# A change to a kernel

A Trainium2 kernel in raw Bass. Each change is traced through the code before it is run; then its result is given, and at the end why.

## The inputs

From the reference program:

~~~python
kernel_name = 'mk_recurrent_d1_jaxref_r4_5c5fb3'
~~~

The reference program's inputs, by name, type and shape:

~~~text
L0_attn_x: float32 [32, 512, 256]
L0_attn_x_proj_w: float32 [64, 256]
L0_attn_dt_proj_w: float32 [256, 32]
L0_attn_dt_proj_b: float32 [256]
L0_attn_A_log: float32 [256, 16]
L0_attn_D: float32 [256]
L0_attn_x_proj_b_w: float32 [64, 256]
L0_attn_dt_proj_b_w: float32 [256, 32]
L0_attn_dt_proj_b_b: float32 [256]
L0_attn_A_b_log: float32 [256, 16]
L0_attn_D_b: float32 [256]
L0_ffn_Wp1: float32 [256, 128]
L0_ffn_bp1: float32 [128]
L0_ffn_Wp2: float32 [128, 8]
L0_ffn_bp2: float32 [8]
L0_ffn_W1: float32 [8, 256, 512]
L0_ffn_b1: float32 [8, 512]
L0_ffn_W2: float32 [8, 512, 256]
L0_ffn_b2: float32 [8, 256]
L0_ffn_Wo: float32 [256, 256]
L0_ffn_bo: float32 [256]
~~~

## The kernel

This version passes the check below. Parts that the changes do not touch are left out, as marked.

~~~python
import concourse.bass as bass
from concourse import mybir
from contextlib import ExitStack
def mamba_moe_block(nc, x, xw_f, dtw_f, dtb_f, alog_f, d_f, xw_b, dtw_b, dtb_b, alog_b, d_b,
                    wp1, bp1, wp2, bp2, w1, b1, w2, b2, wo, bo,
                    w2o_dram, bias_dram, b_dram, out):
    f32, bf16, u32 = mybir.dt.float32, mybir.dt.bfloat16, mybir.dt.uint32
    f32r = mybir.dt.float32r
    ALU, ACT = mybir.AluOpType, mybir.ActivationFunctionType
    NB, T, D = x.shape
    P = 128
    DT = D // P
    C = T // P
    N = alog_f.shape[1]
    R = dtw_f.shape[1]
    NE, _, F = w1.shape
    FT = F // P
    STEPS = 2 * N
    UNITS = 13
    RING = 4
    DSLOTS = 2
    HSLOTS = 4
    BRING, CRING, C_AHEAD = 6, 5, 3
    TSLOTS, XSLOTS = 3, 3
    MEAN, SCALE, SHIFT, NORM = 0, 1, 3, 6
    TRANS, XNT, PROJECT, HIGH, LOW = (6, 7), (8, 9), (8, 9), 11, 12
    B_TURN, B_COPY = 11, 13
    EXPAND, ABS = (14, 15, 24, 25), (16, 17, 26, 27)
    EXP, LN, SQUARE, RATIO = (18, 27), (19, 28), (20, 29), (21, 30)
    LOG1P, STEPSIZE, DX, CUT = (26, 36), (27, 39), (28, 43), (29, 44)
    DX_TURN, DX_COPY = (28, 29, 44, 45), (30, 31, 46, 47)
    FFN_IN, HIDDEN, GELU = (16, 16, 18, 18, 20, 20, 22, 22), (18, 20, 22, 24), 31
    FFN_OUT, GATE = (31, 31, 32, 32, 34, 34, 35, 35), (35, 38)
    FFN_OUT_FIRST, GATE_FIRST = (33, 33, 34, 34, 36, 36, 37, 37), (36, 38)
    Y_OUT, Y_RESIDUAL = 1, 4
    SKIP = {0: ((0, 0), (2, 0)), 1: ((0, 1), (1, 0), (1, 1), (2, 1)), 4: ((3, 0), (3, 1))}
    TURNED, SCALED_AT, TURN_LEAD = (5, 6, 8, 9, 11, 13, 14, 15, 22, 24, 26, 28, 29, 30), (1, 2, 3, 4, 5, 7, 9, 10, 17, 19, 21, 23, 24, 25), 3
    POOL_B = [s for s in range(STEPS) if s not in TURNED]
    POOL_C, C_LAG, ADD_LAG = (2, 4, 5, 7, 9, 10, 11, 12, 16, 18, 20, 22, 24, 26, 27), 4, 2
    ON_DVE = [s for s in range(STEPS) if s not in POOL_C]
    NT, NBX, ND, NPC = len(TURNED), len(POOL_B), len(ON_DVE), len(POOL_C)
    ADDED = [s for i in range(STEPS + ADD_LAG) for s in ((i - ADD_LAG,) if i - ADD_LAG in POOL_C else ()) + ((i,) if i in ON_DVE else ())]
    FIRST_TURNED = [next(i for i, s in enumerate(TURNED) if s >= g * N) for g in range(2)]
    NO_CARRY, LEAST_RATE = 1e20, 1e-16
    AHEAD, AHEAD_NEXT = {5: 8, 14: 22, 15: 24, 16: 26, 23: 28, 26: 29, 27: 30}, {29: 5}
    EPS, FFN_SCALE = 1e-5, 0.3
    LN_SCALE, LN_SHIFT = 0.6110144853591919, 0.6499999761581421
    SQ_SCALE, SQ_SHIFT = 0.19103506207466125, -1.1882922649383545
    RATIO_SCALE, RATIO_SHIFT = -0.547777533531189, -0.11567272990942001
    ctx = ExitStack()
    with ctx:
        def sb(name, shape, dt=f32):
            return ctx.enter_context(nc.sbuf_tensor(name, shape, dt))
        def pb2(name, shape):
            return ctx.enter_context(nc.psum_tensor(name, shape, f32))
        def sem(name):
            return ctx.enter_context(nc.semaphore(name))
        ident = sb("ident", [P, P])
        selector = sb("selector", [P, 2 * N], f32r)
        ones_row = sb("ones_row", [1, P])
        eps = sb("eps", [P, 1])
        ln_shift = sb("ln_shift", [P, 1])
        sq_shift = sb("sq_shift", [P, 1])
        ratio_shift = sb("ratio_shift", [P, 1])
        wx = sb("wx", [P, DT, P])
        dtw_high = sb("dtw_high", [P, 2, DT, P], f32r)
        dtw_low = sb("dtw_low", [P, 2, DT, P], f32r)
        dtb = sb("dtb", [P, 2, DT])
        alog = sb("alog", [P, 2, DT, N])
        rate = sb("rate", [P, 2, DT, N])
        dskip = sb("dskip", [P, 2, DT])
        dsum = sb("dsum", [P, DT])
        dskip_diag = sb("dskip_diag", [P, DT, P])
        b2T = sb("b2T", [P, DT, NE])
        bias_part = sb("bias_part", [NE, 3, D], bf16)
        ones3 = sb("ones3", [3, P], bf16)
        xl_stats = sb("xl_stats", [NB, 6])
        xl_mv = sb("xl_mv", [NB, 2])
        xl_ln = sb("xl_ln", [NB, 1])
        xl_rs = sb("xl_rs", [NB, 1])
        xl_nwt = sb("xl_nwt", [NB, 2])
        xl_shift = sb("xl_shift", [NB, 1])
        xlT = sb("xlT", [P, DT, NB])
        bp1_sb = sb("bp1_sb", [P, 1])
        wp2_sb = sb("wp2_sb", [P, NE])
        bp2_row = sb("bp2_row", [1, NE])
        hA = sb("hA", [P, NB])
        lmax = sb("lmax", [NB, 8])
        lneg = sb("lneg", [NB, 1])
        lexp = sb("lexp", [NB, NE])
        lsum = sb("lsum", [NB, 1])
        lrec = sb("lrec", [NB, 1])
        probs = sb("probs", [NB, NE])
        pmax = sb("pmax", [NB, 8])
        pidx = sb("pidx", [NB, 8], u32)
        expert_row = sb("expert_row", [1, NB], u32)
        xin = sb("xin", [P, C, D])
        stats = sb("stats", [P, C, 6])
        mv = sb("mv", [P, C, 2])
        lnv = sb("lnv", [P, C])
        rs = sb("rs", [P, C])
        nvar = sb("nvar", [P, C])
        rsq = sb("rsq", [P, C])
        nwt = sb("nwt", [P, C])
        half_eps = sb("half_eps", [P, 1])
        shift = sb("shift", [P, C])
        xn = sb("xn", [P, C, D])
        xnT = sb("xnT", [P, 2, DT, T])
        high = sb("high", [P, T], f32r)
        low = sb("low", [P, T], f32r)
        dbc = sb("dbc", [P, 2, 2, T], f32r)
        ex = sb("ex", [P, 2, DT, T])
        lg = sb("lg", [P, DT, T])
        c_sb = sb("c_sb", [P, CRING, T])
        delta = sb("delta", [P, 3, DT, T])
        dx = sb("dx", [P, 2, DT, T])
        dxT = sb("dxT", [P, 2, C, D])
        btok = sb("btok", [P, 2, C, 2, N])
        dxb = sb("dxb", [P, XSLOTS, C, D])
        decay_sb = sb("decay_sb", [P, TSLOTS, DT, T])
        w1_sb = sb("w1_sb", [P, DT, F])
        w2o_sb = sb("w2o_sb", [P, FT, D])
# ... lines 123 to 126 left out
        projected = sb("projected", [P, T])
        b_sb = sb("b_sb", [P, BRING, T])
        bx = sb("bx", [P, RING, DT, T])
        hs = sb("hs", [P, HSLOTS, DT, T])
# ... lines 131 to 136 left out
        wo_sb = decay_sb[:, 1, 1, :].rearrange("p (k n) -> p k n", k=DT)
        bo_row, bias_rest, bias_rest2, bias_sum = dxb[0:1, 0, 0, :], dxb[0:NE, 0, 1, :], dxb[0:NE, 0, 2, :], dxb[0:NE, 0, 3, :]
        w2_in = (w2o_sb, xres)
        w2T_sb = [hc[:, a, :, :] for a in range(2)]
        w2T = [w2T_sb[a].rearrange("p a (j k f) -> p (a j) k f", k=DT, f=P) for a in range(2)]
        w2o_st = (og, zz)
        dps = [pb2("decay0", [P, DT, T]), pb2("decay1", [P, DT, T])]
        cps = pb2("c", [P, T])
        yps = pb2("y", [P, C, D])
        fps = pb2("front", [P, T])
        y_bank = [yps[:, 2 * h:2 * h + 2, :].rearrange("p c d -> p (c d)") for h in range(2)]
        w2T_ps, w2o_ps = y_bank, [[dps[a][:, h, :] for h in range(2)] for a in range(2)]
        router_ps, wx_ps, dtw_ps, bias_ps = cps, cps, fps, cps
        s_wload, s_rload, s_xl = sem("weights_loaded"), sem("router_loaded"), sem("last_tokens_loaded")
# ... lines 151 to 171 left out
        s_proj, s_bstored = sem("projected_copied"), sem("b_stored")
        s_bsb, s_bx = [sem(f"b_loaded{i}") for i in range(BRING)], sem("bx_done")
        s_decay, s_scan, s_cps, s_hc, s_red = (sem(n) for n in ("decay_done", "scan_done", "c_psum", "hc_done", "sum_states_done"))
        s_cut, s_diag, s_decay_sb = sem("delta_cut"), sem("skip_diagonal"), sem("decay_turned_done")
        s_csb, s_hcp = [sem(f"c_loaded{i}") for i in range(CRING)], sem("hc_pool_done")
        s_bturn, s_btok = sem("b_turned"), sem("b_tokens_copied")
        s_dxturn, s_dxT = sem("dx_turned"), sem("dx_tokens_copied")
        s_dxb, s_bxT = sem("dx_scaled"), sem("bx_turned")
        s_passed = sem("wait_passed")
        s_yg, s_out, s_store = sem("yg_done"), sem("out_done"), sem("stored")
        def wait(eng, s, value):
            if not isinstance(value, int) or value > 0:
                eng.wait_ge(s, value)
        def wait_alone(eng, s, value):
            if not isinstance(value, int) or value > 0:
                eng.wait_ge(s, value)
                eng.sem_inc(s_passed, 1)
        def on_dve(s):
            return sum(1 for v in ON_DVE if v < s)
        def on_pool(s):
            return sum(1 for v in POOL_C if v < s)
        def on_turn(s):
            return sum(1 for v in TURNED if v < s)
        def on_bx(s):
            return sum(1 for v in POOL_B if v < s)
        def added_through(row, s):
            if s < 0:
                row, s = row - 1, s + STEPS
            return row * STEPS + ADDED.index(s) + 1
        def rows(body):
            def run(eng):
                for row in range(NB):
                    body(row, row % 2, row == NB - 1)
            return run
# ... lines 206 to 211 left out
        def one(view, row):
            return view[row] if isinstance(row, int) else view[bass.ds(row, 1)].squeeze(0)
        block = ctx.enter_context(nc.Block())
        @block.sync
        def _(sp):
# ... lines 217 to 231 left out
            for g, (bias, al, dd) in enumerate(((dtb_f, alog_f, d_f), (dtb_b, alog_b, d_b))):
                sp.dma_start(dtb[:, g, :], bias.rearrange("(k p) -> p k", p=P), allow_slow_non_contiguous=True).then_inc(s_wload, 16)
                sp.dma_start(alog[:, g, :, :], al.rearrange("(k p) n -> p k n", p=P)).then_inc(s_wload, 16)
                sp.dma_start(dskip[:, g, :], dd.rearrange("(k p) -> p k", p=P), allow_slow_non_contiguous=True).then_inc(s_wload, 16)
            sp.dma_start(bo_row[:, :], bo.rearrange("(a n) -> a n", a=1)).then_inc(s_wload, 16)
            for k in range(DT):
                sp.dma_start(b2T[:, k, :], b2[:, k * P:(k + 1) * P].rearrange("e p -> p e"),
                             allow_slow_non_contiguous=True).then_inc(s_b2T, 16)
            def load_w2(e):
                sp.wait_ge(s_w2T, 2 * e - 2)
                sp.dma_start(w2_in[e % 2][:, :, :], w2_v[e]).then_inc(s_w2[e % 2], 16)
            def store_w2o(e):
                sp.wait_ge(s_w2oc, 2 * e + 2)
                sp.dma_start(w2o_v[e], w2o_st[e % 2][:, :, :]).then_inc(s_w2st[e % 2], 16)
            def expert_of(row):
                return sp.value_load(expert_row[0:1, row:row + 1], min_val=0, max_val=NE - 1)
            def load_w1(row, sel):
                sp.dma_start(w1_sb[:, :, :], one(w1_v, sel)).then_inc(s_w1, 16)
                sp.dma_start(b1_sb[:, :], one(b1_v, sel), allow_slow_non_contiguous=True).then_inc(s_w1, 16)
            def load_w2o(row, sel):
                sp.dma_start(w2o_sb[:, :, :], one(w2o_v, sel)).then_inc(s_w, 16)
                sp.dma_start(bias3[:, :], one(bias_dram, sel)).then_inc(s_w, 16)
            def load_expert(row):
                wait_alone(sp, s_pf, row * UNITS)
                wait_alone(sp, s_gelu, row)
                sel = expert_of(row)
                load_w1(row, sel)
                load_w2o(row, sel)
            def load_x(row):
                wait_alone(sp, s_xn, row * C)
                sp.dma_start(xin[:, :, :], one(x_rows, row)).then_inc(s_x, 16)
            def store(row):
                wait_alone(sp, s_out, row + 1)
                sp.dma_start(one(out_rows, row), og[:, :, :]).then_inc(s_store, 16)
            def load_residual(row):
                wait_alone(sp, s_out, row)
                sp.dma_start(xres[:, :, :], one(x_rows, row)).then_inc(s_xr, 16)
            def move_bc(row, par):
                wait_alone(sp, s_cps, (row - 1) * ND)
                wait_alone(sp, s_lo, row + 1)
                for g in range(2):
                    for a, part in enumerate((high, low)):
                        sp.dma_start(dbc[64 * a:64 * a + 64, par, g, :].bitcast(f32),
                                     part[64 * g:64 * g + 64, :].bitcast(f32)).then_inc(s_dbc, 16)
                wait_alone(sp, s_proj, row + 1)
                for g in range(2):
                    sp.dma_start(b_dram[par, g], projected[64 * g + R:64 * g + 64, :]).then_inc(s_bstored, 16)
            def load_b(row, par, j):
                wait_alone(sp, s_bx, row * NBX + j - BRING + 1)
                if j == 0:
                    wait_alone(sp, s_bstored, row * 32 + 32)
                g, n = POOL_B[j] // N, POOL_B[j] % N
                a = (row * NBX + j) % BRING
                sp.dma_start(b_sb[:, a, :], b_dram[par, g, n:n + 1, :].broadcast_to([P, T])).then_inc(s_bsb[a], 16)
            def load_c(row, par, i):
                wait_alone(sp, s_hcp, row * NPC + i - CRING + 1)
                if i < C_AHEAD:
                    wait_alone(sp, s_bstored, row * 32 + 32)
                g, n = POOL_C[i] // N, POOL_C[i] % N
                a = (row * NPC + i) % CRING
                sp.dma_start(c_sb[:, a, :], b_dram[par, g, N + n:N + n + 1, :].broadcast_to([P, T])).then_inc(s_csb[a], 16)
            load_w2(2)
# ... lines 294 to 298 left out
            store_w2o(1)
            for j in range(BRING - 1):
                load_b(0, 0, j)
            for j in range(C_AHEAD):
                load_c(0, 0, j)
            load_w2(5)
            store_w2o(2)
            sp.wait_ge(s_rv, 10)
            sp.dma_start(expert_row[:, :], pidx[:, 0:1], allow_slow_non_contiguous=True).then_inc(s_sel_row, 16)
            sp.wait_ge(s_sel_row, 16)
            load_w1(0, expert_of(0))
# ... lines 310 to 321 left out
            def body(row, par, last):
                first, second_last = isinstance(row, int) and row == 0, isinstance(row, int) and row == NB - 2
                for s in range(STEPS):
                    if s in POOL_B:
                        j = on_bx(s) + BRING - 1
                        if j < NBX:
                            load_b(row, par, j)
                        elif not last:
                            load_b(row + 1, 1 - par, j - NBX)
                    if s - C_LAG in POOL_C:
                        i = on_pool(s - C_LAG) + C_AHEAD
                        if i < NPC:
                            load_c(row, par, i)
# ... lines 335 to 350 left out
        def _(pool):
            nc.gpsimd.memset(dtw_raw[:, :, :, :], 0.0).then_inc(s_dtz, 1)
            nc.gpsimd.memset(ident[:, :], 0.0).then_inc(s_ident0, 1)
            nc.gpsimd.memset(ones_row[:, :], 1.0).then_inc(s_const, 1)
            nc.gpsimd.memset(eps[:, :], EPS).then_inc(s_const, 1)
# ... lines 356 to 360 left out
            pool.wait_ge(s_ident0, 1)
            nc.gpsimd.affine_select(out=ident[:, :], in_=ident[:, :], compare_op=ALU.not_equal, fill=1.0, base=0,
                                    pattern=[[-1, P]], channel_multiplier=1).then_inc(s_ident, 1)
            def step_x(row, par, g):
                pool.wait_ge(s_delta, row * 2 + g + 1)
                pool.wait_ge(s_xnT, row * 2 + 2)
                wait(pool, s_dxturn, (row - 1) * 2 * DT + g * DT + DT)
                nc.gpsimd.tensor_tensor(dx[:, g, :, :], delta[:, g * (1 + par), :, :], xnT[:, par, :, :], ALU.mult).then_inc(s_dx, 1)
            def cut(row, par, g):
                pool.wait_ge(s_dx, row * 2 + g + 1)
                later, edge = (1, 0) if g == 0 else (0, T - 1)
                nc.gpsimd.memset(delta[:, g * (1 + par), later, edge:edge + 1], NO_CARRY).then_inc(s_cut, 1)
            def log1p(row, g):
                pool.wait_ge(s_ratio, row * 2 + g + 1)
                nc.gpsimd.tensor_tensor(lg[:, :, :], lg[:, :, :], ex[:, g, :, :], ALU.mult).then_inc(s_log1p, 1)
            def step_size(row, par, g):
                pool.wait_ge(s_log1p, row * 2 + g + 1)
                pool.wait_ge(s_relu, row * 4 + 2 * g + 2)
                nc.gpsimd.tensor_tensor(delta[:, g * (1 + par), :, :], lg[:, :, :], delta[:, g * (1 + par), :, :], ALU.add).then_inc(s_delta, 1)
            def times_c(row, s):
                pool.wait_ge(s_scan, row * STEPS + s + 1)
                i = row * NPC + on_pool(s)
                pool.wait_ge(s_csb[i % CRING], i // CRING * 16 + 16)
                wait(pool, s_red, added_through(row, s - RING))
                nc.gpsimd.tensor_tensor(hc[:, s % RING, :, :], hs[:, s % HSLOTS, :, :],
                                        c_sb[:, i % CRING, :].unsqueeze(1).broadcast_to([P, DT, T]), ALU.mult).then_inc(s_hcp, 1)
            def times_b(row, s):
                g, i = s // N, row * NBX + on_bx(s)
                pool.wait_ge(s_bsb[i % BRING], i // BRING * 16 + 16)
                if s % N == 0:
                    pool.wait_ge(s_dx, row * 2 + g + 1)
                used = i - RING
                wait(pool, s_scan, used // NBX * STEPS + POOL_B[used % NBX] + 1)
                nc.gpsimd.tensor_tensor(bx[:, i % RING, :, :], dx[:, g, :, :],
                                        b_sb[:, i % BRING, :].unsqueeze(1).broadcast_to([P, DT, T]),
                                        ALU.mult).then_inc(s_bx, 1)
            def residual(row):
                pool.wait_ge(s_yg, row + 1)
                pool.wait_ge(s_xr, row * 16 + 16)
                nc.gpsimd.tensor_tensor(og[:, :, :], og[:, :, :], xres[:, :, :], ALU.add).then_inc(s_out, 1)
            def front(row, par, s):
                if s in LOG1P:
                    log1p(row, LOG1P.index(s))
                if s in STEPSIZE:
                    step_size(row, par, STEPSIZE.index(s))
                if s in DX:
                    step_x(row, par, DX.index(s))
                if s in CUT:
                    cut(row, par, CUT.index(s))
            log1p(0, 0)
            step_size(0, 0, 0)
            step_x(0, 0, 0)
            cut(0, 0, 0)
            def body(row, par, last):
                for s in range(STEPS):
                    if s in POOL_B:
                        times_b(row, s)
                    if s - C_LAG in POOL_C:
                        times_c(row, s - C_LAG)
                    front(row, par, s + STEPS)
                    if not last:
                        front(row + 1, 1 - par, s)
                    if s == Y_RESIDUAL and not (isinstance(row, int) and row == 0):
                        residual(row - 1)
            rows(body)(pool)
            residual(NB - 1)
        @block.scalar
        def _(act):
            A = nc.scalar.activation
            exp_ln = "natural_log_exp_and_others"
            act.preload_act_table_set(exp_ln)
            def normalise_scale(row):
                act.wait_ge(s_mv, row * C + C)
                wait(act, s_shift, row)
                A(lnv[:, :], mv[:, :, 1], ACT.Ln, bias=eps[:, :]).then_inc(s_ln, 1)
                A(nvar[:, :], mv[:, :, 1], ACT.Identity, scale=-0.5, bias=half_eps[:, :]).then_inc(s_sqr, 1)
                act.wait_ge(s_ln, row + 1)
                A(rs[:, :], lnv[:, :], ACT.Exp, scale=-0.5).then_inc(s_rs, 1)
                act.wait_ge(s_rs, row + 1)
                A(rsq[:, :], rs[:, :], ACT.Square).then_inc(s_sqr, 1)
            def normalise(row):
                act.wait_ge(s_shift, row + 1)
                wait(act, s_zz, row * 2)
                for c in range(C):
                    A(xn[:, c, :], xin[:, c, :], ACT.Identity, scale=rs[:, c:c + 1], bias=shift[:, c:c + 1]).then_inc(s_xn, 1)
            def copy_xnT(row, par, k):
                act.wait_ge(s_pf, row * UNITS + k + 1)
                if k == 0:
                    wait(act, s_red, (row - 1) * STEPS)
                    wait(act, s_dx, (row - 1) * 2)
                A(xnT[:, par, k, :], fps[:, :], ACT.Copy).then_inc(s_xnT, 1)
            def high_part(row):
                act.wait_ge(s_pf, row * UNITS + 3)
                wait(act, s_dbc, row * 64)
                A(high[:, :], fps[:, :], ACT.Copy).then_inc(s_hi, 1)
                wait(act, s_bstored, row * 32)
                A(projected[:, :], fps[:, :], ACT.Copy).then_inc(s_proj, 1)
            def copy_btok(row, par):
                act.wait_ge(s_bturn, row + 1)
                A(btok[:, par, :, :, :], fps[:, :].rearrange("p (c g r) -> p c g r", c=C, g=2)[:, :, :, R:R + N],
                  ACT.Copy).then_inc(s_btok, 1)
            def copy_dxT(row, i):
                g, half = i // 2, i % 2
                act.wait_ge(s_dxturn, row * 4 + i + 1)
                A(dxT[:, g, 2 * half:2 * half + 2, :], fps[:, :].rearrange("p (c d) -> p c d", c=2), ACT.Copy).then_inc(s_dxT, 1)
            def scale_dx(row, par, i):
                g, n = TURNED[i] // N, TURNED[i] % N
                if i == 0:
                    act.wait_ge(s_btok, row + 1)
                if i in FIRST_TURNED:
                    act.wait_ge(s_dxT, row * 4 + g * 2 + 2)
                wait(act, s_bxT, row * NT + i - XSLOTS + 1)
                for c in range(C):
                    A(dxb[:, (row * NT + i) % XSLOTS, c, :], dxT[:, g, c, :], ACT.Copy, scale=btok[:, par, c, g, n:n + 1]).then_inc(s_dxb, 1)
            def absolute(row, par, q):
                g, k = q // DT, q % DT
                act.wait_ge(s_pf, row * UNITS + 4 + q + (g * FT if row else 0))
                wait(act, s_log1p, (row - 1) * 2 + g + 1)
                bank = fps
                A(ex[:, g, k, :], bank[:, :], ACT.Abs, bias=dtb[:, g, k:k + 1]).then_inc(s_abs, 1)
                wait(act, s_dx, (row - 1) * 2 + 1 - g)
                wait(act, s_decay, DT * ((row - 1) * NBX + (1 - g) * (N - FIRST_TURNED[1])))
                wait(act, s_decay_sb, DT * ((row - 1) * NT + (1 - g) * FIRST_TURNED[1]))
                A(delta[:, g * (1 + par), k, :], bank[:, :], ACT.Relu, bias=dtb[:, g, k:k + 1]).then_inc(s_relu, 1)
            def exp_abs(row, g):
                act.wait_ge(s_abs, row * 4 + 2 * g + 2)
                A(ex[:, g, :, :], ex[:, g, :, :], ACT.Exp, scale=-1.0).then_inc(s_ex, 1)
            def log_one_plus(row, g):
                act.wait_ge(s_ex, row * 2 + g + 1)
                wait(act, s_delta, row * 2 + g)
                A(lg[:, :, :], ex[:, g, :, :], ACT.Ln, scale=LN_SCALE, bias=ln_shift[:, :]).then_inc(s_lg, 1)
            def square(row, g):
                act.wait_ge(s_lg, row * 2 + g + 1)
                A(lg[:, :, :], lg[:, :, :], ACT.Square, scale=SQ_SCALE, bias=sq_shift[:, :]).then_inc(s_sq, 1)
            def ratio(row, g):
                act.wait_ge(s_sq, row * 2 + g + 1)
                A(lg[:, :, :], lg[:, :, :], ACT.Square, scale=RATIO_SCALE, bias=ratio_shift[:, :]).then_inc(s_ratio, 1)
            def hidden(row, j):
                act.wait_ge(s_pf, row * UNITS + 6 + j + (0 if row else 2))
                if j == 0:
                    act.wait_ge(s_w1, row * 32 + 32)
                A(hT[:, j, :], fps[:, :], ACT.Identity, bias=b1_sb[:, j:j + 1]).then_inc(s_hid, 1)
            def gate_input(row, v):
                act.wait_ge(s_pf, row * UNITS + 12 + v)
                if v == 0:
                    wait(act, s_yg, row)
                A(zz[:, 2 * v:2 * v + 2, :], fps[:, :].rearrange("p (c d) -> p c d", c=2), ACT.Copy).then_inc(s_zz, 1)
            def gelu(row):
                act.wait_ge(s_hid, row * FT + FT)
                A(hT[:, :, :], hT[:, :, :], ACT.Gelu).then_inc(s_gelu, 1)
            def silu(row):
                act.wait_ge(s_zz, row * 2 + 2)
                A(zz[:, :, :], zz[:, :, :], ACT.Silu).then_inc(s_gate, 1)
            def drain(row, par, s):
                if s in XNT:
                    copy_xnT(row, par, XNT.index(s))
                if s == HIGH:
                    high_part(row)
                if s == B_COPY:
                    copy_btok(row, par)
                if s in DX_COPY:
                    copy_dxT(row, DX_COPY.index(s))
                if s in ABS:
                    absolute(row, par, ABS.index(s))
                if s in HIDDEN:
                    hidden(row, HIDDEN.index(s))
                at = GATE if row else GATE_FIRST
                if s in at:
                    gate_input(row, at.index(s))
            def front(row, par, s):
                if s == SCALE:
                    normalise_scale(row)
                if s == NORM:
                    normalise(row)
                if s in EXP:
                    exp_abs(row, EXP.index(s))
                if s in SQUARE:
                    square(row, SQUARE.index(s))
                if s in RATIO:
                    ratio(row, RATIO.index(s))
                if s in LN:
                    log_one_plus(row, LN.index(s))
                if s == GELU:
                    gelu(row)
            def copy_w2o(e, h):
                a = e % 2
                if h == 0:
                    wait(act, s_w2st[a], e // 2 * 16)
                act.wait_ge(s_w2o, 2 * e + h + 1)
                A(w2o_st[a][:, 2 * h:2 * h + 2, :], w2o_ps[a][h][:, :].rearrange("p (j d) -> p j d", j=2),
                  ACT.Copy, scale=FFN_SCALE).then_inc(s_w2oc, 1)
            def decay_of(row, par, s, to, k):
                g, n = s // N, s % N
                return A(to[:, k, :], delta[:, g * (1 + par), k, :], ACT.Exp, scale=rate[:, g, k, n:n + 1])
            def make_decay(row, par, s):
                act.wait_ge(s_cut, row * 2 + s // N + 1)
                if s in TURNED:
                    i = row * NT + TURNED.index(s)
                    used = i - TSLOTS
                    wait(act, s_scan, used // NT * STEPS + TURNED[used % NT] + 1)
                    for k in range(DT):
                        decay_of(row, par, s, decay_sb[:, i % TSLOTS, :, :], k).then_inc(s_decay_sb, 1)
                else:
                    wait(act, s_scan, row * STEPS + s - DSLOTS + 1)
                    for k in range(DT):
                        decay_of(row, par, s, dps[s % DSLOTS], k).then_inc(s_decay, 1)
            act.wait_ge(s_const, 7)
            normalise_scale(0)
# ... lines 569 to 572 left out
            act.wait_ge(s_ra, 1)
            A(xl_rs[:, :], xl_ln[:, :], ACT.Exp, scale=-0.5).then_inc(s_ra, 1)
            act.wait_ge(s_rv, 3)
            A(xnl[:, :], xl[:, :], ACT.Identity, scale=xl_rs[:, :], bias=xl_shift[:, :]).then_inc(s_ra, 1)
            copy_w2o(0, 0)
            copy_w2o(0, 1)
# ... lines 579 to 628 left out
            def body(row, par, last):
                for s in range(STEPS):
# ... lines 631 to 635 left out
                    if not last and s not in DX_COPY[:DT]:
                        drain(row + 1, 1 - par, s)
                    if s + DSLOTS < STEPS:
                        if s + DSLOTS not in AHEAD.values() and (row == 0 or s + DSLOTS not in AHEAD_NEXT.values()):
                            make_decay(row, par, s + DSLOTS)
                    elif not last:
                        make_decay(row + 1, 1 - par, s + DSLOTS - STEPS)
                    if not last and s in DX_COPY[:DT]:
                        drain(row + 1, 1 - par, s)
                    if s in SCALED_AT:
                        scale_dx(row, par, SCALED_AT.index(s))
                    front(row, par, s + STEPS)
                    if s == GELU:
# ... lines 649 to 655 left out
        def _(dve):
            V = nc.vector
            dve.wait_ge(s_ident, 1)
            V.tensor_tensor(selector[:, :], ident[:, R:64], ident[:, 64 + R:P], ALU.add).then_inc(s_sel, 1)
            def mean_variance(row):
                dve.wait_ge(s_x, row * 16 + 16)
                for c in range(C):
                    V.bn_stats(stats[:, c, :], xin[:, c, :]).then_inc(s_bn, 1)
                wait_alone(dve, s_bn, row * C + C)
                for c in range(C):
                    V.bn_aggr(mv[:, c, :], stats[:, c, :]).then_inc(s_mv, 1)
            def shift_of(row):
                dve.wait_ge(s_sqr, row * 2 + 2)
                wait(dve, s_xn, row * C)
                V.tensor_tensor(nwt[:, :], rsq[:, :], nvar[:, :], ALU.mult).then_inc(s_nwt, 1)
                dve.wait_ge(s_nwt, row * 2 + 1)
                V.scalar_tensor_tensor(rs[:, :], nwt[:, :], 1.5, rs[:, :], ALU.add, ALU.mult).then_inc(s_nwt, 1)
                dve.wait_ge(s_nwt, row * 2 + 2)
                V.scalar_tensor_tensor(shift[:, :], mv[:, :, 0], -1.0, rs[:, :], ALU.mult, ALU.mult).then_inc(s_shift, 1)
            def low_part(row):
                dve.wait_ge(s_proj, row + 1)
                V.tensor_tensor(low[:, :], fps[:, :], high[:, :], ALU.subtract).then_inc(s_lo, 1)
            def front(row, par, s):
                if s == MEAN:
                    mean_variance(row)
                if s == SHIFT:
                    shift_of(row)
                if s == LOW:
                    low_part(row)
            def output(row):
                dve.wait_ge(s_red, row * STEPS + STEPS)
                dve.wait_ge(s_gate, row + 1)
                wait(dve, s_store, row * 16)
                V.tensor_tensor(og[:, :, :], yps[:, :, :], zz[:, :, :], ALU.mult).then_inc(s_yg, 1)
            def times_c(row, s):
                dve.wait_ge(s_scan, row * STEPS + s + 1)
                dve.wait_ge(s_cps, row * ND + on_dve(s) + 1)
                wait(dve, s_red, added_through(row, s - RING))
                V.tensor_tensor(hc[:, s % RING, :, :], hs[:, s % HSLOTS, :, :],
                                cps[:, :].unsqueeze(1).broadcast_to([P, DT, T]), ALU.mult).then_inc(s_hc, 1)
            def scan(row, s):
                g, n = s // N, s % N
                u = slice(None) if g == 0 else slice(None, None, -1)
                if s in TURNED:
                    i = row * NT + TURNED.index(s)
                    dve.wait_ge(s_bxT, i + 1)
                    dve.wait_ge(s_decay_sb, DT * i + DT)
                    data, factor = dps[s % DSLOTS][:, :, :], decay_sb[:, i % TSLOTS, :, :]
                else:
                    i = row * NBX + on_bx(s)
                    dve.wait_ge(s_bx, i + 1)
                    dve.wait_ge(s_decay, DT * i + DT)
                    data, factor = bx[:, i % RING, :, :], dps[s % DSLOTS][:, :, :]
                used = s - HSLOTS
                if used % STEPS in POOL_C:
                    wait(dve, s_hcp, (row if used >= 0 else row - 1) * NPC + on_pool(used % STEPS) + 1)
                else:
                    wait(dve, s_hc, (row if used >= 0 else row - 1) * ND + on_dve(used % STEPS) + 1)
                V.tensor_tensor_scan(hs[:, s % HSLOTS, :, :].rearrange("p k t -> p (k t)")[:, u],
                                     factor.rearrange("p k t -> p (k t)")[:, u],
                                     data.rearrange("p k t -> p (k t)")[:, u], 0.0,
                                     ALU.mult, ALU.add).then_inc(s_scan, 1)
            def copy_w2T(e):
                for h in range(2):
                    dve.wait_ge(s_w2T, 2 * e + h + 1)
                    V.tensor_copy(w2T_sb[e % 2][:, h, :], w2T_ps[h]).then_inc(s_w2Tc, 1)
# ... lines 722 to 753 left out
            for k in range(DT):
                V.tensor_scalar(dskip_diag[:, k, :], ident[:, :], dsum[:, k:k + 1], None, ALU.mult).then_inc(s_diag, 1)
            dve.wait_ge(s_rp, 3)
            V.max(lmax[:, :], router_ps[0:NB, 384:384 + NE]).then_inc(s_rv, 1)
# ... lines 758 to 782 left out
            def body(row, par, last):
                for s in range(STEPS):
                    scan(row, s)
                    if s == 0 and row:
                        times_c(row - 1, STEPS - 1)
                    if s == Y_OUT and not (isinstance(row, int) and row == 0):
                        output(row - 1)
                    if s and s - 1 in ON_DVE:
                        times_c(row, s - 1)
                    front(row, par, s + STEPS)
                    if not last:
                        front(row + 1, 1 - par, s)
            rows(body)(dve)
            times_c(NB - 1, STEPS - 1)
            output(NB - 1)
        @block.tensor
        def _(pe):
            M = nc.tensor.matmul
            def transpose_xn(row, k):
                if k == 0:
                    wait(pe, s_zz, row * 2)
                    pe.wait_ge(s_xn, row * C + C)
                else:
                    pe.wait_ge(s_xnT, row * 2 + k)
                for c in range(C):
                    ins = nc.tensor.transpose(fps[:, c * P:(c + 1) * P], xn[:, c, k * P:(k + 1) * P], ident[:, :])
                ins.then_inc(s_pf, 1)
            def project(row, par, k):
                if k == 0:
                    pe.wait_ge(s_xnT, row * 2 + 2)
                ins = M(fps[:, :], wx[:, k, :], xnT[:, par, k, :], start=(k == 0), stop=(k == DT - 1))
                if k == DT - 1:
                    ins.then_inc(s_pf, 1)
            def turn_b(row):
                pe.wait_ge(s_lo, row + 1)
                pe.wait_ge(s_proj, row + 1)
                for c in range(C):
                    ins = nc.tensor.transpose(fps[:, c * P:(c + 1) * P], projected[:, c * P:(c + 1) * P], ident[:, :])
                ins.then_inc(s_bturn, 1)
            def turn_dx(row, i, last):
                g, half = i // 2, i % 2
                if half:
                    pe.wait_ge(s_dxT, row * 4 + i)
                else:
                    if g == 0 and row == 0:
                        pe.wait_ge(s_hid, FT)
                    elif g == 0:
                        pe.wait_ge(s_relu, row * 4 + 4)
                    elif last:
                        pe.wait_ge(s_zz, row * 2 + 2)
                    else:
                        pe.wait_ge(s_btok, row + 2)
                    pe.wait_ge(s_dx, row * 2 + g + 1)
                for c in range(2):
                    for k in range(DT):
                        at = c * D + k * P
                        ins = nc.tensor.transpose(fps[:, at:at + P], dx[:, g, k, (2 * half + c) * P:(2 * half + c + 1) * P], ident[:, :])
                ins.then_inc(s_dxturn, 1)
            def expand_delta(row, par, q):
                g, k = q // DT, q % DT
                if q == 0:
                    pe.wait_ge(s_btok, row + 1)
                    wait(pe, s_dxT, row * 4)
                elif q == 2 and row:
                    pe.wait_ge(s_hid, row * FT + FT)
                else:
                    pe.wait_ge(s_relu, row * 4 + q)
                if q == 0:
                    pe.wait_ge(s_dbc, row * 64 + 64)
                M(fps[:, :], dtw_high[:, g, k, :], dbc[:, par, g, :], start=True, stop=False)
                M(fps[:, :], dtw_low[:, g, k, :], dbc[:, par, g, :], start=False, stop=True).then_inc(s_pf, 1)
            def ffn_in(row, par, j, k):
                if k == 0:
                    if j == 0:
                        pe.wait_ge(s_relu, row * 4 + (2 if row else 4))
                        pe.wait_ge(s_w1, row * 32 + 32)
                    else:
                        pe.wait_ge(s_hid, row * FT + j)
                ins = M(fps[:, :], w1_sb[:, k, j * P:(j + 1) * P], xnT[:, par, k, :], start=(k == 0), stop=(k == DT - 1))
                if k == DT - 1:
                    ins.then_inc(s_pf, 1)
            def ffn_out(row, part):
                v, h, half = part // 4, part // 2 % 2, part % 2
                c, to = 2 * v + h, fps[:, h * D:(h + 1) * D]
                if part % 4 == 0:
                    if v == 0:
                        pe.wait_ge(s_dxT, row * 4 + 2)
                        pe.wait_ge(s_gelu, row + 1)
                        pe.wait_ge(s_w, row * 32 + 32)
                    else:
                        pe.wait_ge(s_zz, row * 2 + 1)
                for j in range(half * 2, half * 2 + 2):
                    M(to, hT[:, j, c * P:(c + 1) * P], w2o_sb[:, j, :], start=(j == 0), stop=False)
                if half:
                    M(to, ones3[:, :], bias3[:, :], start=False, stop=False)
                    ins = M(to, ident[:, :], xn[:, c, :], start=False, stop=True)
                    if h:
                        ins.then_inc(s_pf, 1)
            def front(row, par, s, last=False):
                if s in TRANS:
                    transpose_xn(row, TRANS.index(s))
                if s in PROJECT:
                    project(row, par, PROJECT.index(s))
                if s == B_TURN:
                    turn_b(row)
                if s in DX_TURN:
                    turn_dx(row, DX_TURN.index(s), last)
                if s in EXPAND:
                    expand_delta(row, par, EXPAND.index(s))
                for i in range(2 * FT):
                    if FFN_IN[i] == s:
                        ffn_in(row, par, i // 2, i % 2)
                for i in range(8):
                    if (FFN_OUT if row else FFN_OUT_FIRST)[i] == s:
                        ffn_out(row, i)
            def turn_bx(row, i):
                s = TURNED[i]
                pe.wait_ge(s_dxb, row * C * NT + C * i + C)
                wait(pe, s_scan, row * STEPS + s - DSLOTS + 1)
                for k in range(DT):
                    for c in range(C):
                        ins = nc.tensor.transpose(dps[s % DSLOTS][:, k, c * P:(c + 1) * P],
                                                  dxb[:, (row * NT + i) % XSLOTS, c, k * P:(k + 1) * P], ident[:, :])
                ins.then_inc(s_bxT, 1)
            def broadcast_c(row, par, s):
                wait(pe, s_hc, row * ND + on_dve(s))
                g, n = s // N, s % N
                M(cps[:, :], selector[:, N + n:N + n + 1].broadcast_to([P, P]), dbc[:, par, g, :], start=True, stop=True).then_inc(s_cps, 1)
            def skip_term(row, par, s):
                if s == 0:
                    wait(pe, s_yg, row)
                for c, k in SKIP[s]:
                    M(yps[:, c, k * P:(k + 1) * P], xnT[:, par, k, c * P:(c + 1) * P], dskip_diag[:, k, :],
                      start=(c % 2 == 0 and k == 0), stop=False, skip_group_check=True)
            def add_state(row, s):
                if s in POOL_C:
                    pe.wait_ge(s_hcp, row * NPC + on_pool(s) + 1)
                else:
                    pe.wait_ge(s_hc, row * ND + on_dve(s) + 1)
                for c in range(C):
                    for k in range(DT):
                        ins = M(yps[:, c, k * P:(k + 1) * P], hc[:, s % RING, k, c * P:(c + 1) * P], ident[:, :],
                                start=False, stop=(s == ADDED[-1]), is_transpose=True, skip_group_check=True)
                ins.then_inc(s_red, 1)
            def turn_w2(e):
                pe.wait_ge(s_w2[e % 2], e // 2 * 16 + 16)
                wait(pe, s_w2Tc, 2 * e)
                for h in range(2):
                    for j in range(2):
                        for k in range(DT):
                            ins = nc.tensor.transpose(w2T_ps[h][:, (j * DT + k) * P:(j * DT + k + 1) * P],
                                                      w2_in[e % 2][:, 2 * h + j, k * P:(k + 1) * P], ident[:, :])
                    ins.then_inc(s_w2T, 1)
            def times_wo(e, h):
                pe.wait_ge(s_w2Tc, 2 * e + h + 1)
                wait(pe, s_w2oc, 2 * e + h - 3)
                for j in range(2):
                    for k in range(DT):
                        ins = M(w2o_ps[e % 2][h][:, j * D:(j + 1) * D], w2T[e % 2][:, 2 * h + j, k, :], wo_sb[:, k, :],
                                start=(k == 0), stop=(k == DT - 1))
                ins.then_inc(s_w2o, 1)
            pe.wait_ge(s_ident, 1)
            pe.wait_ge(s_xw, 6 * 16)
            for k in range(DT):
                ins = nc.tensor.transpose(wx_ps[:, k * P:(k + 1) * P], xw_raw[:, k * P:(k + 1) * P], ident[:, :])
            ins.then_inc(s_xwT, 1)
            for g in range(2):
                for k in range(DT):
                    ins = nc.tensor.transpose(dtw_ps[:, (2 * g + k) * P:(2 * g + k + 1) * P], dtw_raw[:, g, k, :], ident[:, :])
            ins.then_inc(s_dtwT, 1)
            turn_w2(0)
            pe.wait_ge(s_wev, 3)
            transpose_xn(0, 0)
            turn_w2(1)
            pe.wait_ge(s_wo, 16)
            times_wo(0, 0)
            times_wo(0, 1)
            transpose_xn(0, 1)
            pe.wait_ge(s_ra, 3)
            for k in range(DT):
                ins = nc.tensor.transpose(router_ps[:, k * NB:(k + 1) * NB], xnl[:, k * P:(k + 1) * P], ident[0:NB, 0:NB])
            ins.then_inc(s_rp, 1)
            times_wo(1, 0)
            project(0, 0, 0)
            project(0, 0, 1)
            pe.wait_ge(s_rload, 4 * 16)
            pe.wait_ge(s_rv, 4)
            for k in range(DT):
                ins = M(router_ps[:, 256:256 + NB], wp1_sb[:, k, :], xlT[:, k, :], start=(k == 0), stop=(k == DT - 1))
            ins.then_inc(s_rp, 1)
            times_wo(1, 1)
            turn_w2(2)
            turn_b(0)
            times_wo(2, 0)
            times_wo(2, 1)
            pe.wait_ge(s_sel, 1)
            expand_delta(0, 0, 0)
            pe.wait_ge(s_const, 7)
            pe.wait_ge(s_ra, 4)
            M(router_ps[0:NB, 384:384 + NE], hA[:, :], wp2_sb[:, :], start=True, stop=False)
            M(router_ps[0:NB, 384:384 + NE], ones_row[:, 0:NB], bp2_row[:, :], start=False, stop=True).then_inc(s_rp, 1)
            turn_w2(3)
            expand_delta(0, 0, 1)
# ... lines 986 to 992 left out
            for k in range(DT):
                M(bias_ps[0:NE, 0:D], b2T[:, k, :], wo_sb[:, k, :], start=(k == 0), stop=False)
            M(bias_ps[0:NE, 0:D], ones_row[:, 0:NE], bo_row[:, :], start=False, stop=True).then_inc(s_bias, 1)
            turn_w2(4)
            times_wo(4, 0)
# ... lines 998 to 1021 left out
            def body(row, par, last):
                for s in range(STEPS):
                    if s + 1 in ON_DVE:
                        broadcast_c(row, par, s + 1)
                    elif s + 1 == STEPS and not last:
                        broadcast_c(row + 1, 1 - par, 0)
                    if s + TURN_LEAD in TURNED:
                        turn_bx(row, TURNED.index(s + TURN_LEAD))
                    if s in SKIP:
                        skip_term(row, par, s)
                    if s - ADD_LAG in POOL_C:
                        add_state(row, s - ADD_LAG)
                    if s in ON_DVE:
                        add_state(row, s)
# ... lines 1036 to 1039 left out
_INS = ["L0_attn_x", "L0_attn_x_proj_w", "L0_attn_dt_proj_w", "L0_attn_dt_proj_b", "L0_attn_A_log", "L0_attn_D",
# ... lines 1041 to 1043 left out
def kernel(**inputs):
# ... lines 1045 to 1049 left out
    for name in _INS:
        a = _np.ascontiguousarray(inputs[name])
        arrays[f"in_{name}_dram"] = a
        args.append(nc.dram_tensor(f"in_{name}_dram", a.shape, mybir.dt.from_np(a.dtype), kind="ExternalInput").ap())
    ne, f, d = inputs["L0_ffn_W2"].shape
    w2o = nc.dram_tensor("w2o_scratch", (ne, f, d), mybir.dt.float32, kind="Internal").ap()
    bias = nc.dram_tensor("bias_scratch", (ne, 3, d), mybir.dt.bfloat16, kind="Internal").ap()
    b = nc.dram_tensor("b_scratch", (2, 2, 2 * inputs["L0_attn_A_log"].shape[1], inputs["L0_attn_x"].shape[1]), mybir.dt.float32, kind="Internal").ap()
    out = nc.dram_tensor("out_0_dram", inputs["L0_attn_x"].shape, mybir.dt.float32, kind="ExternalOutput").ap()
# ... lines 1059 to 1062 left out
~~~

## The check

Each version is built for the chip and then run in the instruction-level simulator with its race detector on. The run must end, and the outputs must be finite and agree with the reference within bounds. A version can fail by a data race, a semaphore race, a deadlock, NaN or inf, wrong values, a read of memory that it has not written, or a refusal by the build. The simulator fills memory that was never written with NaN and refuses most reads of bytes that still belong to an earlier tile.

## Change 1, to the kernel above

~~~diff
--- before.py
+++ after.py
@@ -20,8 +20,8 @@
     RING = 4
     DSLOTS = 2
     HSLOTS = 4
-    BRING, CRING, C_AHEAD = 6, 5, 3
-    TSLOTS, XSLOTS = 3, 3
+    BRING, CRING, C_AHEAD = 5, 5, 3
+    TSLOTS, XSLOTS = 3, 4
     MEAN, SCALE, SHIFT, NORM = 0, 1, 3, 6
     TRANS, XNT, PROJECT, HIGH, LOW = (6, 7), (8, 9), (8, 9), 11, 12
     B_TURN, B_COPY = 11, 13
@@ -34,10 +34,11 @@
     FFN_OUT_FIRST, GATE_FIRST = (33, 33, 34, 34, 36, 36, 37, 37), (36, 38)
     Y_OUT, Y_RESIDUAL = 1, 4
     SKIP = {0: ((0, 0), (2, 0)), 1: ((0, 1), (1, 0), (1, 1), (2, 1)), 4: ((3, 0), (3, 1))}
-    TURNED, SCALED_AT, TURN_LEAD = (5, 6, 8, 9, 11, 13, 14, 15, 22, 24, 26, 28, 29, 30), (1, 2, 3, 4, 5, 7, 9, 10, 17, 19, 21, 23, 24, 25), 3
+    TURNED, SCALED_AT, TURN_LEAD = (5, 6, 8, 9, 10, 11, 12, 13, 14, 15, 22, 24, 26, 28, 29, 30), (1, 2, 3, 4, 5, 7, 8, 9, 10, 11, 17, 19, 21, 23, 24, 25), 3
     POOL_B = [s for s in range(STEPS) if s not in TURNED]
-    POOL_C, C_LAG, ADD_LAG = (2, 4, 5, 7, 9, 10, 11, 12, 16, 18, 20, 22, 24, 26, 27), 4, 2
+    POOL_C, C_LAG, ADD_LAG = (2, 4, 5, 7, 8, 9, 10, 11, 12, 16, 18, 20, 22, 24, 26, 27), 4, 2
     ON_DVE = [s for s in range(STEPS) if s not in POOL_C]
+    DIAGONAL = (5, 6, 8, 9, 10, 11, 12, 13)
     NT, NBX, ND, NPC = len(TURNED), len(POOL_B), len(ON_DVE), len(POOL_C)
     ADDED = [s for i in range(STEPS + ADD_LAG) for s in ((i - ADD_LAG,) if i - ADD_LAG in POOL_C else ()) + ((i,) if i in ON_DVE else ())]
     FIRST_TURNED = [next(i for i, s in enumerate(TURNED) if s >= g * N) for g in range(2)]
@@ -461,6 +462,7 @@
                   ACT.Copy).then_inc(s_btok, 1)
             def copy_dxT(row, i):
                 g, half = i // 2, i % 2
+                wait(act, s_bxT, (row - 1) * NT + (FIRST_TURNED[1] if g == 0 else NT))
                 act.wait_ge(s_dxturn, row * 4 + i + 1)
                 A(dxT[:, g, 2 * half:2 * half + 2, :], fps[:, :].rearrange("p (c d) -> p c d", c=2), ACT.Copy).then_inc(s_dxT, 1)
             def scale_dx(row, par, i):
@@ -471,7 +473,10 @@
                     act.wait_ge(s_dxT, row * 4 + g * 2 + 2)
                 wait(act, s_bxT, row * NT + i - XSLOTS + 1)
                 for c in range(C):
-                    A(dxb[:, (row * NT + i) % XSLOTS, c, :], dxT[:, g, c, :], ACT.Copy, scale=btok[:, par, c, g, n:n + 1]).then_inc(s_dxb, 1)
+                    if TURNED[i] in DIAGONAL:
+                        A(dxb[:, (row * NT + i) % XSLOTS, c, 0:P], ident[:, :], ACT.Copy, scale=btok[:, par, c, g, n:n + 1]).then_inc(s_dxb, 1)
+                    else:
+                        A(dxb[:, (row * NT + i) % XSLOTS, c, :], dxT[:, g, c, :], ACT.Copy, scale=btok[:, par, c, g, n:n + 1]).then_inc(s_dxb, 1)
             def absolute(row, par, q):
                 g, k = q // DT, q % DT
                 act.wait_ge(s_pf, row * UNITS + 4 + q + (g * FT if row else 0))
@@ -899,10 +904,15 @@
                 s = TURNED[i]
                 pe.wait_ge(s_dxb, row * C * NT + C * i + C)
                 wait(pe, s_scan, row * STEPS + s - DSLOTS + 1)
+                slot = (row * NT + i) % XSLOTS
                 for k in range(DT):
                     for c in range(C):
-                        ins = nc.tensor.transpose(dps[s % DSLOTS][:, k, c * P:(c + 1) * P],
-                                                  dxb[:, (row * NT + i) % XSLOTS, c, k * P:(k + 1) * P], ident[:, :])
+                        if s in DIAGONAL:
+                            ins = M(dps[s % DSLOTS][:, k, c * P:(c + 1) * P], dxT[:, s // N, c, k * P:(k + 1) * P],
+                                    dxb[:, slot, c, 0:P], start=True, stop=True)
+                        else:
+                            ins = nc.tensor.transpose(dps[s % DSLOTS][:, k, c * P:(c + 1) * P],
+                                                      dxb[:, slot, c, k * P:(k + 1) * P], ident[:, :])
                 ins.then_inc(s_bxT, 1)
             def broadcast_c(row, par, s):
                 wait(pe, s_hc, row * ND + on_dve(s))
~~~

### Trace

1. The hunks, in order:
- Constants: `BRING` 6→5 (`b_sb`, `s_bsb`); `XSLOTS` 3→4 (`dxb`).
- `TURNED`/`SCALED_AT`: steps 10 and 12 join, scaled at 8 and 11 among others. `POOL_C` gains 8. New `DIAGONAL`. `NT`, `NBX`, `ND`, `NPC` change.
- `copy_dxT`: a new wait on `s_bxT`.
- `scale_dx`: for a diagonal step, ACT writes `ident*btok` into `dxb[..., c, 0:P]`.
- `turn_bx`: for a diagonal step, a matmul of `dxT` against that diagonal into `dps`.

2. Derived numbers. The selector slice `ident[:, R:64]` is 2N wide, STEPS = 32 gives N = 16, so R = 32. `y_bank` and the 512-column PSUM tiles give T = 512, C = 4, D = 256, DT = 2.
- `TURNED` by index: 5,6,8,9,10,11,12,13,14,15,22,24,26,28,29,30, so NT = 16.
- `SCALED_AT` has 16 entries too.
- `POOL_B` = 0-4,7,16-21,23,25,27,31, so NBX = 16.
- `POOL_C` has 16, so NPC = ND = 16. `ON_DVE` = 0,1,3,6,13,14,15,17,19,21,23,25,28-31.
- `FIRST_TURNED` = [0, 10].

3. Do the `b_sb` ring trips agree? The prologue loads j = 0..3 (`range(BRING - 1)`); at s = 0 SP loads j = 4. `load_b` waits `s_bx >= row*16 + j - 4`, which means the reader of j-5, the same slot, has finished. The reader waits `s_bsb[i % 5] >= i // 5 * 16 + 16`, with one DMA per slot in flight, so the full 16 is awaited as the Trainium skill (DMA) asks. The next row's j = 0 is loaded at `POOL_B[12]` = 23, formerly 21, so the `s_bstored` wait is met later than before, not earlier. `move_bc`'s call lies in left-out lines. Closed on the printed arithmetic.

4. The `c_sb` ring with NPC = 16: at SP step s, i = on_pool(s-4)+3, and it waits `s_hcp` for i-4, the reader of i-5. The wrap comes at on_pool = 13, `POOL_C[13]` = 24, s = 28; the old list also wrapped at 28. The else branch of `load_c` is left out.

5. Step 8 moves from DVE to Pool. `times_c` on Pool runs at Pool step 12, waits scan(8) and `added_through(row, 4)`. `scan(12)` writes `hs` slot 0 after step 8's reader: `used` = 8 is in `POOL_C`, so it waits `s_hcp` for on_pool(8)+1 = 5. PE adds 8 at step 10; `ADDED` is built from the same lists in the same Pool-then-DVE order. `broadcast_c` for 13 at PE step 12 waits `s_hc` through step 6, the previous `cps` reader. These agree.

6. Decay order. ACT produces turned decays for 5, 6, then 8 ahead (s = 5), 9 (s = 7), 10 (s = 8), 11, 12 (s = 10), 13, 14, 15, then 22 at s = 14, 24, 26, 28, 29, 30. That is monotone in i, so `DT*i + DT` counts are right. With `TSLOTS` = 3: i = 4 waits scan(6), i = 5 scan(8), i = 6 scan(9), i = 10 scan(13), i = 12 scan(15). The `AHEAD` call sites are left out; all `AHEAD` values remain turned. `absolute` waits N-10 = 6 non-turned decays and 10 turned ones for g = 0, matching the lists.

7. Can PE, ACT, DVE and Pool block each other? Turns occur at PE steps 2,3,5,6,7,8,9,10,11,12,19,21,23,25,26,27.
- PE 7, i = 4: needs the ACT step 5 scale and scan(8). Scan(8) needs PE 5, decay 8 from ACT 5, and Pool step 8 (`times_c(4)`).
- PE 9, i = 6: needs ACT 8 and scan(10). Scan(10) needs PE 7, decay 10 from ACT 8, `s_hc` of 6 (DVE 7, whose broadcast is PE 5). ACT 8 first drains `copy_xnT(row+1, 0)`, fed by PE 6.
- PE 10, i = 7: ACT 9 and scan(11), which needs PE 8 and Pool 11.
- PE 11: scan(12), hence Pool 12, which needs `s_red` through 4, added at PE 6.
- PE 12, i = 9: ACT 11. Its `high_part` needs the projection of PE 9; its scale waits `s_bxT` for i = 5, PE 8.
- PE `add_state(9)` at step 11 needs Pool 13, whose inputs are scan(9) and the add of 5 (PE 7).
- Tail: i = 13 at ACT 23 waits i = 9, long done.
Every edge goes to an earlier item; no cycle appears.

8. The new `copy_dxT` wait. Row 0: (−1)*16+10 is negative and skipped. Row r+1, g = 0 is copied at ACT 30/31 and waits `r*16 + 10`, reached at PE 12. g = 1 at steps 14/15 of a row waits the previous row's 16. Neither blocks. Does it protect `dxT`? Diagonal steps are i = 0..7, all g = 0, covered by 10.

9. Is `dxT` written before PE reads it? `scale_dx` at i = 0 waits `s_dxT >= row*4 + 2`, so both halves are in; ACT is in order, and PE then waits `s_dxb >= row*64 + 4i + 4`. The order passes through ACT. `ident` on ACT: PE waited `s_ident` before the transposes whose results ACT awaits (`s_bturn` to `s_btok`). `dxb[...,0:P]` is exactly what PE reads; columns P:D of a diagonal slot are not read. Slot reuse waits `s_bxT` of i-4, matching `XSLOTS` = 4.

10. Values. The Trainium skill (TensorE) says a matmul is `lhsT.T @ rhs`: out[d,t'] = Σ_t dxT[t,d]·diag[t,t'] = dxT[t',d]·b[t']. The transpose gave the same. The off-diagonal zeros multiply finite data. Operands are f32 SBUF, 128×128, output f32 within one bank, legal as in `project`.

11. PSUM flags. Four `start=True` matmuls share a bank. The Trainium skill (PSUM) says the start flag clears bits, not data; nothing accumulates in those groups, so earlier columns survive. Bank use: `turn_bx` waits scan(s-2), the last reader of `dps[s % 2]`; the ACT decay of 16 waits scan(14). Slot 0 runs 10, 12, 14, 16, each behind a scan. No collision.

12. Space: `dxb` grows 4096 bytes, `b_sb` shrinks 2048, net +2048 per partition. The printed large tensors plus likely left-out ones approach the ~208 KiB usable, but `hc`, `hT`, `og` and aliases are in left-out lines, so the total cannot be formed. An alias into `b_sb[:, 5]` cannot be ruled out either; the printed aliases into `dxb` and `decay_sb` use slot 0 and slot 1, both still present.

13. Weighing: no fault was found. The riskiest new access is PE reading `dxT` directly while ACT refills it for the next row; `wait(act, s_bxT, (row - 1) * NT + ...)` closes it. The residue is space. The forecast is that the version should pass.

Verdict before the run: it passes the check (chance of passing: 77 in 100).

### Result

The version passed the check. It also gave the right result on a Trainium2 chip.

## Why change 1 passed

A near version failed with a data race:

~~~text
RaceCondition: Single-core race (core 0)
READ(decay_sb) without proper synchronization with prior op WRITE(decay_sb) which is Activation instruction #204, but this READ is only synchronized with Activation instructions through #194.
Prior Instruction I-9850 : ACT Activation wait:S[scan_done]>=23 out=[dt.float32@decay_sb_set:[[3072, 128], [1, 512]]] in=[dt.float32@delta_set+1024:[[3072, 128], [1, 512]], 0, dt.float32@rate_set+43:[[64, 128], [1, 1]], 0] func=ActivationFunctionType.Exp  update:S[decay_turned_done]++1
[cut]
~~~

From that version to this one:

~~~diff
--- before.py
+++ after.py
@@ -35,9 +35,9 @@
     Y_OUT, Y_RESIDUAL = 1, 4
     SKIP = {0: ((0, 0), (2, 0)), 1: ((0, 1), (1, 0), (1, 1), (2, 1)), 4: ((3, 0), (3, 1))}
-    TURNED, SCALED_AT, TURN_LEAD = (5, 6, 8, 9, 11, 12, 13, 14, 15, 22, 24, 26, 27, 28, 29, 30), (1, 2, 3, 4, 5, 7, 8, 9, 11, 17, 19, 21, 22, 23, 24, 25), 3
+    TURNED, SCALED_AT, TURN_LEAD = (5, 6, 8, 9, 10, 11, 12, 13, 14, 15, 22, 24, 26, 28, 29, 30), (1, 2, 3, 4, 5, 7, 8, 9, 10, 11, 17, 19, 21, 23, 24, 25), 3
     POOL_B = [s for s in range(STEPS) if s not in TURNED]
     POOL_C, C_LAG, ADD_LAG = (2, 4, 5, 7, 8, 9, 10, 11, 12, 16, 18, 20, 22, 24, 26, 27), 4, 2
     ON_DVE = [s for s in range(STEPS) if s not in POOL_C]
-    DIAGONAL = (5, 6, 8, 9, 11, 12, 13, 27)
+    DIAGONAL = (5, 6, 8, 9, 10, 11, 12, 13)
     NT, NBX, ND, NPC = len(TURNED), len(POOL_B), len(ON_DVE), len(POOL_C)
     ADDED = [s for i in range(STEPS + ADD_LAG) for s in ((i - ADD_LAG,) if i - ADD_LAG in POOL_C else ()) + ((i,) if i in ON_DVE else ())]
~~~

The easiest place to break is the shared count `s_decay_sb`. `scan` waits `dve.wait_ge(s_decay_sb, DT * i + DT)`, which proves step i's decay only if ACT makes turned decays in order of i. That rule follows from the code.

`AHEAD` is unchanged and holds `23: 28`. In the near version 27 is turned with i = 12, but it is not among `AHEAD`'s values, so `make_decay(row, par, s + DSLOTS)` makes it at ACT step 25, after 28 (i = 13) at step 23. Steps i = 0..11 give 24 increments and 28 gives two more, so the 26 that `scan(27)` awaits is met before 27's decay exists.

The message fits. `rate_set+43` is g = 1, k = 0, n = 11, which is step 27. `S[scan_done]>=23` is the wait on scan(22), that is `TURNED[9]`, for i = 12. The output starts at slot 12 % 3 = 0. The reader is cut off; it is likely `scan(27)`.

Here 27 leaves `TURNED`: it writes `dps` and counts on `s_decay`. Step 10 enters instead and is made at step 8, between 9 (step 7) and 11 (step 9). The later turned decays 22, 24, 26, 28, 29, 30 come at 14, 15, 16, 23, 26, 27, so the order holds.

The trace in hindsight. The forecast was right. Step 6 decided it: it lists the turned decays in the order ACT makes them and finds them "monotone in i, so `DT*i + DT` counts are right", the very property the near version lacks. No step that the forecast rests on is false; step 1 is loose, since 8 and 11 are the entries new to `SCALED_AT`, while steps 10 and 12 themselves are scaled at 5 and 8, as step 7 uses them. Step 13 ranked the refill of `dxT` as riskiest; the printed near run failed on decay order instead. Steps 3, 4 and 6 touch left-out lines (`move_bc`'s call, the else branch of `load_c`, the `AHEAD` call sites), and step 12 could form no space total. The pass settles step 12's doubts about space and about an alias into `b_sb[:, 5]`, and shows no cycle of the kind step 7 looked for.

To carry over. When a list of steps shares one counting semaphore and a separate table such as `AHEAD` makes some steps early, list the real production order after every edit to the list and check that it follows the index used in the wait.
